# A change to a kernel

A Trainium2 kernel in raw Bass. Each change is traced through the code before it is run; then its result is given, and at the end why.

## The inputs

From the reference program:

~~~python
kernel_name = 'mk_conv_attn_hybrid_d2_conv_nchw128_r2_bd0cf8'
~~~

The reference program's inputs, by name, type and shape:

~~~text
x: float32 [16, 64, 56, 56]
L0_conv_w2: float32 [64, 64, 1, 3]
L0_conv_p6w: float32 [1, 64, 7, 1]
L0_conv_w7: float32 [64, 1, 1, 5]
L0_conv_w8: float32 [64, 1, 5, 5]
L0_conv_p9w: float32 [1, 1, 7, 64]
L1_attn_mask: bool [4, 2048]
L1_attn_wq_w: float32 [1024, 64]
L1_attn_wq_b: float32 [1024]
L1_attn_wk_w: float32 [1024, 64]
L1_attn_wk_b: float32 [1024]
L1_attn_wv_w: float32 [1024, 64]
L1_attn_wv_b: float32 [1024]
L1_attn_dense_w: float32 [64, 1024]
L1_attn_dense_b: float32 [64]
L1_ffn_gate_w: float32 [32, 64]
L1_ffn_gate_b: float32 [32]
L1_ffn_weight1: float32 [32, 65, 256]
L1_ffn_weight2: float32 [32, 257, 64]
~~~

## The kernel

This version passes the check below. Parts that the changes do not touch are left out, as marked.

~~~python
import math
import concourse.bass as bass
from concourse import mybir
from contextlib import ExitStack
F32, F16, BF16 = mybir.dt.float32, mybir.dt.float16, mybir.dt.bfloat16
ALU = mybir.AluOpType
ACT = mybir.ActivationFunctionType
AX = mybir.AxisListType
P = 128
IMAGES, C, H, W = 16, 64, 56, 56
S = H * W
PAIRS = IMAGES // 2
HEADS = 16
FEAT = HEADS * C
NCHUNK = FEAT // P
ROWS = 8
PIX = ROWS * W
NPIX = S // PIX
TILES = (S + P - 1) // P
LAST = S - (TILES - 1) * P
GROUP = 2 * PIX // P
GROUPS = [(g, min(GROUP, TILES - g)) for g in range(0, TILES, GROUP)]
NG = len(GROUPS)
SUB = PIX // 4
COLGROUP = 8
STEPS = 2 * NPIX
EXPERTS, HIDDEN = 32, 256
PADH, PITCH = H + 8, W + 6
GSIZE = 4 + PADH * PITCH + 8
PADH2, PADW2 = H + 6, W + 4
SPLIT = PITCH // 2
COLS = SPLIT + 6
HALFP = 2 * H
COLGROUPS = [(g, min(COLGROUP, COLS - g)) for g in range(0, COLS, COLGROUP)]
STRIP = 32
TURN = STRIP // 2
STRIPS = P // STRIP
KTILES = 2 * TILES
TAPS = [(8, k) for k in range(25)] + [(7, k) for k in (0, 1, 3, 4)]
POOL_UNITS = 3
POOL_PIECES = 25 * POOL_UNITS
DVE_PIECES = 25 * (NG - POOL_UNITS)
PIECES = DVE_PIECES + (len(TAPS) - 25) * NG
YT_TILES = [None, None, 0, 1]
SUM_TILES = [None, None, 1, 5]
STD_TILES = [None, None, 6, 10]
SCALE_TILES = [None, None, 8, 12]
SPLIT_TILES = [None, 0, 9, 13]
UTS_TILES = [None, 2, 12, 18]
DIAGONALS = 8
HALVES = (slice(0, C), slice(C, P))
CORR_SCALE = -1.0 / math.sqrt(S * 7 * C)
FIRST_TAPS = TAPS[:25 - DIAGONALS] + TAPS[25:]
FIRST_PIECES = len(FIRST_TAPS) * NG
STATS_TILE, MEAN_TILE, CENTRE_TILE, VAR_TILE, SPREAD_TILE, NORM_TILE = 3, 13, 13, 15, 16, 18
K_PIECES, FRONT_PIECES, Q_PIECES, DRAIN_PIECES = 1, PIECES, (1, 0, 0, 1), 1
PRODUCT_TILE, PRODUCT_SLOT, POOL_LAG = 20, 3, 4
TILE_PRODUCTS = KTILES - PRODUCT_TILE
SLOTS = 4 * STEPS
DEN_LAG, SUM_LAG, RECIP_LAG, COPY_LAG, RB_LAG, OUT_LAG, PARTS_LAG = 4, 5, 5, 9, 10, 11, 15
FOLD_SLOTS = {8 * n + (22 if n < NPIX - 2 else 20): n for n in range(NPIX)}
FRONT_SLOTS = {SLOTS + s: g for g, s in enumerate((1, 3, 5, 7))}
LN2_SLOTS = {31: 0, 47: 1, 61: 2, 69: 3}
ALL_SLOTS = 70
HIDING = 9
LN_EPS, GN_EPS, DEN_EPS = 1e-5, 1e-5, 1e-5
CONV_PARTS = [((2 * g * ROWS, (2 * g + 1) * ROWS), ROWS) for g in range(NG - 1)]
CONV_PARTS += [((H - ROWS, H - ROWS // 2), ROWS // 2)]
def slot_of_step(j, lag):
    return j >= lag and (j - lag) % 4 == 0 and (j - lag) // 4 < STEPS
def tile_rows(t):
    return LAST if t == TILES - 1 else P
class Signal:
    def __init__(self, sem, per_pair, setup=0, unit=1):
        self.sem, self.per, self.setup, self.unit = sem, per_pair, setup, unit
    def first(self, n):
        return self.sem, n * self.unit
    def at(self, pair, n):
        return self.sem, pair * (self.per * self.unit) + (self.setup + n) * self.unit
    def after(self, n):
        return self.sem, (self.setup + PAIRS * self.per + n) * self.unit
def program(nc, x, w2, p6w, w7, w8, p9w, wq_w, wq_b, wk_w, wk_b, wv_w, wv_b, dense_w, dense_b,
            gate_w, gate_b, weight1, weight2, ident_c, avg_c, cst_c, cs_c,
            out, t_keep, w_keep, o_keep, r_keep):
    ctx = ExitStack()
    with ctx:
        ctx.enter_context(nc.allow_non_contiguous_dma(reason="small weights"))
        def sb(name, shape, dtype=F32):
            return ctx.enter_context(nc.sbuf_tensor(name, shape, dtype))
        def signal(name, per_pair=0, setup=0, unit=1):
            return Signal(ctx.enter_context(nc.semaphore(name)), per_pair, setup, unit)
        arena = sb("arena", [P, S + GSIZE + PADH2 * PADW2])
        X = arena[:, 0:S]
        G = arena[:, S:S + GSIZE]
        def g_window(row, col, rows):
            at = 4 + row * PITCH + col
            return G[:, at:at + rows * PITCH].rearrange("p (h w) -> p h w", w=PITCH)[:, :, 0:W]
        T2 = arena[:, S + GSIZE:].rearrange("p (h w) -> p h w", w=PADW2)
        QSIZE = NCHUNK * PIX
        region = sb("region", [P, COLS * P + 2 * S])
        Q = [region[:, i * QSIZE:(i + 1) * QSIZE].rearrange("p (c n) -> p c n", n=PIX) for i in range(3)]
        UCOL = region[:, 0:COLS * P].rearrange("p (j c) -> p j c", c=P)
        un1 = region[:, 0:TILES * P]
        E = region[:, QSIZE:QSIZE + 2 * FEAT].rearrange("p (b f) -> p b f", b=2)
        AT = [region[:, QSIZE + (2 + i) * FEAT:QSIZE + (3 + i) * FEAT] for i in range(2)]
        KT = region[:, QSIZE + 4 * FEAT:QSIZE + 7 * FEAT].rearrange("p (b f) -> p b f", b=3)
        LG = region[0:C, COLS * P:COLS * P + S]
        WT = region[:, COLS * P:COLS * P + TILES * C].rearrange("p (t e) -> p t e", e=C)
        EW = region[0:C, COLS * P + S:COLS * P + 2 * S]
        Y = sb("Y", [P, S])
        un2 = sb("un2", [P, TILES * P])
        UN = {1: un1.rearrange("p (g c) -> p g c", c=C),
              2: un2[:, :].rearrange("p (g c) -> p g c", c=C)}
        UT = {1: un1.rearrange("p (t c) -> p t c", c=P), 2: un2[:, :].rearrange("p (t c) -> p t c", c=P)}
        SQ = sb("SQ", [P, 2 * GROUP, C])
        UHL = sb("UHL", [P, 2 * TILES, 2, C], F16)
        plane = sb("plane", [P, S])
        UTS = [plane[:, i * S // 2:(i + 1) * S // 2].bitcast(F16) for i in range(2)]
        U2 = plane[:, :]
        small = sb("small", [P, S])
        MW = [small[:, i * FEAT:(1 + i) * FEAT].rearrange("p (c o) -> p c o", o=P) for i in range(2)]
        KK = [small[:, 2 * FEAT + i * NCHUNK * STRIP:2 * FEAT + (i + 1) * NCHUNK * STRIP]
# ... lines 123 to 125 left out
        PRODUCT = [uhl.bitcast(F32)[:, i * 2 * PIX:(i + 1) * 2 * PIX] for i in range(3)]
        EQ = sb("EQ", [P, 2, 2, PIX])
        WKH, WKL, WQH, WQL = (sb(n, [P, FEAT], F16) for n in ("WKH", "WKL", "WQH", "WQL"))
        BD = sb("BD", [P, HEADS, P + 2])
# ... lines 130 to 133 left out
        RB = sb("RB", [P, 4, 2 * PIX])
        CST = sb("CST", [P, S])
        CS = sb("CS", [P, TILES, 2])
        IDN = sb("IDN", [P, P])
        IDH = sb("IDH", [P, P], F16)
        AVG = sb("AVG", [P, P])
        SEL = sb("SEL", [P, STRIP])
        FOLD = sb("FOLD", [P, C])
        GWT = sb("GWT", [P, C])
        BOTH = sb("BOTH", [P, C])
        UA = sb("UA", [P, 3, 2, C])
        DS = sb("DS", [P, PIX])
        OS = sb("OS", [P, 2, PIX])
        RR = sb("RR", [P, 2, SUB])
        PT = sb("PT", [C + 1, EXPERTS + 1, IMAGES])
        P6 = sb("P6", [P, 7])
        W8C = sb("W8C", [P, 25])
        W7C = sb("W7C", [P, 5])
        DBC = sb("DBC", [P, 1])
        GBC = sb("GBC", [C, 1])
        NEG1 = sb("NEG1", [P, 1])
        NEGH = sb("NEGH", [P, 1])
        BS = sb("BS", [P, NPIX, 6])
        MV = sb("MV", [P, 8])
        ST = sb("ST", [P, 2, 4, 2 * GROUP])
        MX = sb("MX", [C, 12])
        ps = {a: ctx.enter_context(nc.psum_tensor(f"ps_{a}", [P, 512 * (2 if a in "ABC" else 1)], F32))
              for a in "ABCDE"}
        turn = [0]
        def misc():
            turn[0] += 1
            return "ABC"[turn[0] % 3]
        def front_uses(first=0):
            return [(("t2", g), misc()) for g in range(first, NG)]
        def correlation_uses():
            return [(("ucol", g), misc()) for g in range(len(COLGROUPS))] + [("t3", "D")]
        def back_uses(routing):
            uses = [("t3t", "C"), (("conv", 0), "A"), (("conv", 1), "B"), (("yt", 0), "C"), (("conv", 2), "A"),
                    (("yt", 1), "B")]
            uses += [(("wt", 0), "C"), (("wt", 1), "B"), ("pool", "E")] if routing else []
            uses += [(("conv", 3), "C")] + ([("pool_turned", "E")] if routing else [])
            return uses + [(("uts", 0, 0), "D"), (("uts", 1, 0), "E")]
        def pair_uses(last):
            uses = []
            for k in range(KTILES):
                uses += [(("kp", k), "AB"[k % 2])]
                uses += [(("yt", YT_TILES.index(k)), "C")] if k in YT_TILES else []
                uses += [(("kv", 0, 0), "C")] if k == 2 else []
                if k in UTS_TILES:
                    uses += [(("uts", i, UTS_TILES.index(k)), "DE"[i]) for i in range(2)]
                uses += [("gmean", "E")] if k == MEAN_TILE and not last else []
                uses += [("gvar", "D")] if k == VAR_TILE and not last else []
                uses += [(("kv", 1, 0), "D"), (("kv", 1, 1), "E")] if k == TILES else []
            uses += [(("m", i, g), misc()) for i in range(2) for g in range(2)]
            for j in range(ALL_SLOTS):
                uses += [(("qp", *divmod(j, 4)), "AB"[j % 2])] if j < SLOTS else []
                uses += [(("fold", FOLD_SLOTS[j]), "E")] if j in FOLD_SLOTS else []
                uses += [(("yt2", LN2_SLOTS[j]), "BA"[j % 2])] if j in LN2_SLOTS else []
                uses += [(("rb", *divmod(j - COPY_LAG, 4)), "C")] if 0 <= j - COPY_LAG < SLOTS else []
                uses += [(("dsum", (j - SUM_LAG) // 4), "E")] if slot_of_step(j, SUM_LAG) else []
                uses += [(("den", (j - 2) // 4), "E")] if slot_of_step(j, 2) else []
                uses += [(("t2", FRONT_SLOTS[j]), "AB"[FRONT_SLOTS[j] % 2])] if j in FRONT_SLOTS and not last else []
                uses += [(("out", (j - OUT_LAG) // 4), "D")] if slot_of_step(j, OUT_LAG) else []
            uses += [] if last else correlation_uses()
            uses += [(("u2", g), misc()) for g in range(NG)]
            uses += [(("lg", g), misc()) for g in range(NG)]
            return uses + ([(("wt", g), misc()) for g in range(2)] + [("pool", "D"), ("pool_turned", "E")] if last
                           else back_uses(True))
        final_uses = [(("hid", 0), "A"), (("hid", 1), "B"), (("turn", 0), "C"), (("turn", 1), "A"), ("eo", "B")]
        final_uses += [(("add", q, n), "ABC"[(q * NPIX + n) % 3]) for q in range(PAIRS) for n in range(NPIX)]
        spans = {
            "setup": [(k, misc()) for k in ("wk", "wq", "wd", "vd", "w2", "gw")]
            + [("gmean", misc()), ("gvar", misc())] + front_uses() + correlation_uses() + back_uses(False),
            "loop": pair_uses(False), "last": pair_uses(True), "final": final_uses}
        order, base = {}, {}
        count = dict.fromkeys("ABCDE", 0)
        for span, uses in spans.items():
            base[span] = dict(count)
            for key, a in uses:
                count[a] += 1
                order[span, key] = (a, count[a] - base[span][a])
            if span == "loop":
                per_pair = {a: count[a] - base[span][a] for a in "ABCDE"}
                count = {a: base[span][a] + (PAIRS - 1) * per_pair[a] for a in "ABCDE"}
        filled_s = {a: signal(f"ps_{a}_filled") for a in "ABCDE"}
        emptied_s = {a: signal(f"ps_{a}_emptied") for a in "ABCDE"}
        spare = {a: int(a in "DE") for a in "ABCDE"}
        class Here:
            def __init__(self, span, pair=0):
                self.span, self.pair = span, pair
            def value(self, a, n):
                if self.span == "loop":
                    return self.pair * per_pair[a] + (base["loop"][a] + n)
                return base[self.span][a] + n
            def area(self, key):
                return ps[order[self.span, key][0]]
            def room(self, key):
                a, n = order[self.span, key]
                return emptied_s[a].sem, self.value(a, n - 1 + spare[a])
            def filled(self, key):
                a, n = order[self.span, key]
                return filled_s[a].sem, self.value(a, n)
            def emptied(self, key):
                a, n = order[self.span, key]
                return emptied_s[a].sem, self.value(a, n + spare[a])
            def all_emptied(self, keys):
                return list({order[self.span, k][0]: self.emptied(k) for k in keys}.values())
            def all_before(self, which="ABC"):
                return [(emptied_s[a].sem, self.value(a, spare[a])) for a in which]
            def fill(self, key):
                return filled_s[order[self.span, key][0]].sem, 1
            def empty(self, key):
                return emptied_s[order[self.span, key][0]].sem, 1
        def products_done(k, here):
            if k % TILES == TILES - 1:
                return here.filled(("kv", k // TILES, k // TILES))
            return kv_used.at(here.pair, k + 1 - k // TILES)
# ... lines 251 to 275 left out
        eq_ready = signal("eq_ready", 4 * STEPS)
# ... lines 277 to 296 left out
        WNAT = {n: v[:, 0:NCHUNK * P].rearrange("p (c s d) -> p c s d", s=2, d=C)
                for n, v in (("k", un2), ("q", region), ("v", plane))}
        WB = {n: v[:, NCHUNK * P:NCHUNK * P + NCHUNK] for n, v in (("k", un2), ("q", region), ("v", plane))}
        DN = Y[0:C, 0:FEAT]
        W2N = Y[:, FEAT:FEAT + 3 * C].rearrange("p (i k) -> p i k", k=3)
        W2B = Y[:, 1216:1216 + 3 * P].rearrange("p (k s i) -> p k s i", k=3, s=2)
        GWB = Y[0:C, 1600:1600 + P]
        P9N = Y[:, 1728:1728 + 7 * C].rearrange("p (k b) -> p k b", k=7)
        DIAG = region[:, COLS * P:COLS * P + DIAGONALS * C].rearrange("p (k c) -> p k c", c=C)
        WDT = Y[:, 2304:2304 + NCHUNK * C].rearrange("p (c o) -> p c o", o=C)
# ... lines 307 to 311 left out
        FOURS = EXPERTS // STRIPS
        HROWS = RB[:, :, :].rearrange("p b n -> p (b n)")[:, 0:FOURS * HIDDEN]
        HID = bd[:, 0:2 * FOURS * P].rearrange("p (g a b) -> p g a b", a=2, b=P)
        ONES = bd[0:1, 2 * FOURS * P:2 * FOURS * P + STRIP]
        EO = arena[:, 3 * S:3 * S + FOURS * C]
        OD = EQ[:, :, :, :].rearrange("p b c n -> p (b c n)")[:, 0:PAIRS * P].rearrange("p (q o) -> p q o", o=P)
        LAST_ORDER = [PAIRS - 1] + list(range(PAIRS - 1))
        lower, upper = slice(0, C), slice(C, P)
        ew = slice(COLS * P + S, COLS * P + 2 * S)
        rb = RB[:, :, :].rearrange("p b n -> p (b n)")
        LT = [Y[:, :], CST[:, :], small[:, 0:S], uhl.bitcast(F32)[:, 0:S], un2[:, 0:S], arena[:, S:2 * S],
              rb[:, 0:S], region[:, 0:S]]
        LW = [EW, region[upper, ew], plane[upper, :], plane[lower, :], arena[lower, 0:S],
              arena[upper, 2 * S:3 * S], arena[upper, 0:S], arena[lower, 2 * S:3 * S]]
        LFULL = [region[:, ew], region[:, ew], plane[:, :], plane[:, :], arena[:, 0:S],
                 arena[:, 2 * S:3 * S], arena[:, 0:S], arena[:, 2 * S:3 * S]]
        LDUE = [[1], [1], [2, 3], [3], [4, 6], [5, 7], [6], [7]]
        block = ctx.enter_context(nc.Block())
        @block.sync
        def _(sp):
# ... lines 332 to 354 left out
            def pair_of_images(here):
# ... lines 356 to 362 left out
                for s in range(STEPS):
# ... lines 364 to 368 left out
                    for h in range(2):
                        if s >= 1:
                            sp.wait_ge(*here.filled(("rb", s - 1, 2 * h + 1)))
                        for i in range(2):
                            at = HEADS * (s % 2) + NCHUNK * i + 4 * h
                            sp.dma_start(RB[HALVES[i], 2 * h:2 * h + 2, :].rearrange("p b n -> p (b n)"),
                                         bass.AP(r_keep.tensor, r_keep.offset + at * PIX,
                                                 [[0, C], [1, 4 * PIX]]))\
                                .then_inc(spread_loaded[h].sem, 16)
                sp.wait_ge(*here.emptied(("fold", NPIX - 1)))
                if here.span == "loop":
                    sp.dma_start(t_keep[bass.ds(pair * P, P), :], Y[:, :]).then_inc(t_stored.sem, 16)
# ... lines 381 to 386 left out
            def load_t(k):
                q = LAST_ORDER[k]
                sp.dma_start(LT[k], t_keep[q * P:(q + 1) * P, :]).then_inc(last_t[k - 1].sem, 16)
            def load_w(k):
                q = LAST_ORDER[k]
                sp.dma_start(LW[k], w_keep[q * C:(q + 1) * C, :]).then_inc(last_w[k - 1].sem, 16)
# ... lines 393 to 405 left out
            load_t(3)
            sp.wait_ge(*Here("last").emptied("pool_turned"))
            sp.dma_start(B2S, weight2[:, HIDDEN:HIDDEN + 1, :].rearrange("e a o -> a e o"))\
                .then_inc(w2_loaded.sem, 16)
            load_t(4)
            sp.wait_ge(*end.emptied(("hid", 1)))
            load_w(4)
            load_t(5)
            load_w(5)
            sp.wait_ge(*end.emptied("eo"))
            for j in range(STRIPS):
                sp.dma_start(o_keep.rearrange("i (g j) o -> j i g o", j=STRIPS)[j],
# ... lines 418 to 438 left out
        def _(pool):
# ... lines 440 to 452 left out
            def deviations(sums, std, pair, g, turn):
                pool.wait_ge(*sums.at(pair, g + 1))
                pool.tensor_scalar(ST[:, g % 2, 2, :], ST[:, g % 2, 1, :], 1.0 / C, LN_EPS, ALU.mult, ALU.add)\
                    .then_inc(variance.sem, 1)
                pool.wait_ge(*turn)
                pool.tensor_tensor(out=ST[:, g % 2, 3, :], in0=ST[:, g % 2, 2, :], op=ALU.pow,
                                   in1=NEGH[:, 0:1].broadcast_to([P, 2 * GROUP])).then_inc(std.sem, 1)
            def group_norm(here):
                pool.wait_ge(*here.emptied("gvar"))
                pool.tensor_tensor(out=MV[:, 7:8], in0=MV[:, 6:7], in1=NEGH[:, 0:1], op=ALU.pow)\
                    .then_inc(gn_scale.sem, 1)
            def pair_of_images(here):
                pair = here.pair
                def tap_sum(m):
                    cut = slice(m % POOL_UNITS * 2 * PIX, (m % POOL_UNITS + 1) * 2 * PIX)
                    if m >= POOL_UNITS:
                        pool.wait_ge(*pool_taps.at(pair + 1, m - POOL_UNITS + 1))
                    pool.wait_ge(*product_ready.at(pair + 1, m + 1))
                    pool.tensor_tensor(out=X[:, cut], in0=X[:, cut], in1=PRODUCT[m % 3],
                                       op=ALU.add).then_inc(pool_taps.sem, 1)
                for k in range(KTILES):
                    i, t = divmod(k, TILES)
                    if i == 0 and t % GROUP == 0:
                        pool.wait_ge(*un1_ready.at(pair, t // GROUP + 1))
# ... lines 477 to 503 left out
            pair_of_images(Here("last", PAIRS - 1))
            pool.wait_ge(*Here("last").emptied("pool_turned"))
            pool.memset(OD, 0.0).then_inc(od_zeroed.sem, 1)
        @block.scalar
        def _(act):
            act.wait_ge(*zeroed.first(1))
            act.wait_ge(*loaded.first(1))
            def front(here, groups):
                for g in groups:
                    key, (parts, rows) = ("t2", g), CONV_PARTS[g]
                    act.wait_ge(*here.filled(key))
                    for b, row in enumerate(parts):
                        for i in range(2):
                            src = here.area(key)[HALVES[i ^ b], i * 512:i * 512 + rows * W]
                            ins = act.activation(T2[HALVES[i], 3 + row:3 + row + rows, 2:2 + W],
                                                 src.rearrange("p (h w) -> p h w", w=W), ACT.Copy)
                    ins.then_inc(*here.empty(key))
            def tokens(here, which, g):
                key, (t, m) = ({1: "yt", 2: "yt2"}[which], g), GROUPS[g]
                act.wait_ge(*here.filled(key))
                src = here.area(key)[:, 0:m * P].rearrange("p (t c) -> p t c", c=P)
                full = m if g < NG - 1 else m - 1
                ins = act.activation(UT[which][:, t:t + full, :], src[:, 0:full], ACT.Copy)
                if full < m:
                    ins = act.activation(UT[which][0:LAST, t + full, :], src[0:LAST, full], ACT.Copy)
                ins.then_inc(*here.empty(key))
            def high_part(pair, g):
                t, m = GROUPS[g]
                act.wait_ge(*un1_ready.at(pair, g + 1))
                act.activation(UHL[:, 2 * t:2 * t + 2 * m, 0, :], UN[1][:, 2 * t:2 * t + 2 * m, :], ACT.Copy)\
                    .then_inc(u_high.sem, 1)
            def split_tokens(here, g):
                for i in range(2):
                    key, (t, m) = ("uts", i, g), GROUPS[g]
                    n = min(S - t * P, m * P)
                    act.wait_ge(*here.filled(key))
                    act.activation(UTS[i][:, t * P:t * P + n], here.area(key)[:, 0:512].bitcast(F16)[:, 0:n],
                                   ACT.Copy).then_inc(*here.empty(key))
            def routing_weights(here):
                for g in range(2):
                    key, m = ("wt", g), (16 if g == 0 else TILES - 16)
                    act.wait_ge(*here.filled(key))
                    src = here.area(key)[:, 0:m * C].rearrange("p (t e) -> p t e", e=C)
                    full = m if g == 0 else m - 1
                    ins = act.activation(WT[:, 16 * g:16 * g + full, :], src[:, 0:full], ACT.Copy)
                    if full < m:
                        ins = act.activation(WT[0:LAST, 16 * g + full, :], src[0:LAST, full], ACT.Copy)
                    ins.then_inc(*here.empty(key))
            def pool_sums(here):
                act.wait_ge(*here.filled("pool"))
                act.activation(OS[:, 1, 0:P], here.area("pool")[:, 0:P], ACT.Copy).then_inc(*here.empty("pool"))
            def pooled(here):
                act.wait_ge(*here.filled("pool_turned"))
                for i in range(2):
                    ins = act.activation(
                        PT[0:C, 0:EXPERTS, bass.ds(2 * here.pair + i, 1)].rearrange("p e a -> p (e a)"),
                        here.area("pool_turned")[0:C, i * EXPERTS:(i + 1) * EXPERTS], ACT.Copy)
                ins.then_inc(*here.empty("pool_turned"))
            def columns(here):
                for g, (j, m) in enumerate(COLGROUPS):
                    key = ("ucol", g)
                    act.wait_ge(*here.filled(key))
                    act.activation(UCOL[0:HALFP, j:j + m, :],
                                   here.area(key)[0:HALFP, 0:m * P].rearrange("p (j c) -> p j c", c=P),
                                   ACT.Copy).then_inc(*here.empty(key))
# ... lines 569 to 582 left out
            def shares(here):
                act.wait_ge(*lmax_ready.at(here.pair, 1))
                act.activation(EW, LG, ACT.Exp, bias=MX[:, 8:9], accum_out=MX[:, 9:10])\
                    .then_inc(exp_ready.sem, 1)
                act.wait_ge(*l2_ready.at(here.pair, 1))
                act.activation(L2, L2, ACT.Exp, bias=MX[:, 8:9]).then_inc(exp_ready.sem, 1)
            def tap_product(here, pair, m):
                g, k = m % POOL_UNITS, m // POOL_UNITS
                if m == 0:
                    act.wait_ge(*g_ready.at(pair, 1))
                if m >= 3:
                    act.wait_ge(*pool_taps.at(pair, m - 2))
                act.activation(PRODUCT[m % 3].rearrange("p (h w) -> p h w", w=W),
                               g_window(2 * g * ROWS + 2 * (k // 5), 2 * (k % 5) - 4, 2 * ROWS),
                               ACT.Copy, scale=W8C[:, k:k + 1]).then_inc(product_ready.sem, 1)
            def spread_out(here, s, cc):
                key = ("rb", s, cc)
                act.wait_ge(*spread_loaded[cc // 2].at(here.pair, s + 1))
                act.wait_ge(*here.room(key))
                act.activation(here.area(key)[:, :].rearrange("p (c n) -> p c n", c=2)[:, :, 0:PIX],
                               RB[:, cc].rearrange("p (c n) -> p c n", c=2), ACT.Copy)\
                    .then_inc(*here.fill(key))
            def products_out(here, i):
                for b in range(1 + i):
                    key = ("kv", i, b)
                    wide = FEAT // (1 + i)
                    act.wait_ge(*here.filled(key))
                    act.activation(AT[i][:, b * wide:(b + 1) * wide], here.area(key)[:, 0:wide], ACT.Copy)\
                        .then_inc(*here.empty(key))
            def pair_of_images(here):
                pair = here.pair
                for k in range(KTILES):
                    r = tile_rows(k % TILES)
                    act.wait_ge(*here.filled(("kp", k)))
                    act.activation(E[0:r, k % 2], here.area(("kp", k))[0:r, :], ACT.Exp,
                                   bias=NEG1[0:r, 0:1]).then_inc(e_ready.sem, 1)
                    if k in YT_TILES:
                        tokens(here, 1, YT_TILES.index(k))
                    if k in SPLIT_TILES[2:]:
                        high_part(pair, SPLIT_TILES.index(k))
                    if k in UTS_TILES:
                        split_tokens(here, UTS_TILES.index(k))
                    if here.span == "loop" and k >= PRODUCT_TILE:
                        tap_product(here, pair + 1, k - PRODUCT_TILE)
                    if k == TILES + 2:
                        products_out(here, 0)
                products_out(here, 1)
                for j in range(ALL_SLOTS):
                    if j < SLOTS:
                        key = ("qp", *divmod(j, 4))
                        act.wait_ge(*here.filled(key))
                        act.activation(EQ[:, j % 2], here.area(key)[:, :]
                                       .rearrange("p (c n) -> p c n", c=2)[:, :, 0:PIX],
                                       ACT.Exp, bias=NEG1[:, 0:1]).then_inc(eq_ready.sem, 1)
                    if here.span == "loop" and PRODUCT_SLOT <= j < PRODUCT_SLOT + POOL_PIECES - TILE_PRODUCTS:
                        tap_product(here, pair + 1, TILE_PRODUCTS + j - PRODUCT_SLOT)
                    if j in LN2_SLOTS and j >= SLOTS:
                        tokens(here, 2, LN2_SLOTS[j])
                    if 0 <= j - COPY_LAG < SLOTS:
                        spread_out(here, *divmod(j - COPY_LAG, 4))
                    if j in LN2_SLOTS and j < SLOTS:
                        tokens(here, 2, LN2_SLOTS[j])
                    if here.span == "loop" and j in FRONT_SLOTS:
                        front(here, [FRONT_SLOTS[j]])
                if here.span == "loop":
                    columns(here)
                for g, (t, m) in enumerate(GROUPS):
                    key, n = ("u2", g), min(S - t * P, m * P)
                    act.wait_ge(*here.filled(key))
                    act.activation(U2[:, t * P:t * P + n], here.area(key)[:, 0:n], ACT.Copy)\
                        .then_inc(*here.empty(key))
                for g in range(NG):
                    key = ("lg", g)
                    act.wait_ge(*here.filled(key))
                    for n in range(2 * g, min(2 * g + 2, NPIX)):
                        ins = act.activation(LG[:, n * PIX:(n + 1) * PIX], here.area(key)[HALVES[n % 2], 0:PIX],
                                             ACT.Identity, bias=GBC[:, 0:1])
                    ins.then_inc(*here.empty(key))
                if here.span == "loop":
                    back(here, pair + 1, True)
                else:
                    shares(here)
                    routing_weights(here)
                    pool_sums(here)
                    pooled(here)
            start = Here("setup")
            act.wait_ge(*zeroed.first(2))
            front(start, range(NG))
            columns(start)
            back(start, 0, False)
            for pair in range(PAIRS - 1):
                pair_of_images(Here("loop", pair))
            pair_of_images(Here("last", PAIRS - 1))
            end = Here("final")
            for b in range(2):
                key, wide = ("hid", b), FOURS // 2 * HIDDEN
# ... lines 679 to 682 left out
        def _(dve):
            links = [0]
            now = [vstep.first]
            def link(ins):
                links[0] += 1
                ins.then_inc(vstep.sem, 1)
                dve.wait_ge(*now[0](links[0]))
# ... lines 690 to 744 left out
            def group_norm(pair, n):
                if n == 0:
                    dve.wait_ge(*x_loaded.at(pair, 1))
                dve.bn_stats(out=BS[:, n, :], in_=X[:, n * PIX:(n + 1) * PIX]).then_inc(stats.sem, 1)
                if n == NPIX - 1:
                    dve.wait_ge(*stats.at(pair, NPIX))
                    dve.bn_aggr(out=MV[:, 0:2], in_=BS[:, :, :]).then_inc(gn_mean.sem, 1)
            def group_norm_variance(here):
                dve.wait_ge(*here.filled("gmean"))
                link(dve.tensor_copy(MV[:, 2:3], here.area("gmean")[:, 0:1]))
                link(dve.tensor_tensor(out=MV[:, 3:4], in0=MV[:, 0:1], in1=MV[:, 2:3], op=ALU.subtract))
                link(dve.tensor_tensor(out=MV[:, 4:5], in0=MV[:, 3:4], in1=MV[:, 3:4], op=ALU.mult))
                dve.tensor_tensor(out=MV[:, 5:6], in0=MV[:, 4:5], in1=MV[:, 1:2], op=ALU.add)\
                    .then_inc(*here.empty("gmean"))
            def group_norm_spread(here):
                dve.wait_ge(*here.filled("gvar"))
                dve.tensor_scalar(MV[:, 6:7], here.area("gvar")[:, 0:1], GN_EPS, None, ALU.add)\
                    .then_inc(*here.empty("gvar"))
            def group_norm_apply(pair):
                dve.wait_ge(*gn_scale.at(pair, 1))
                dve.tensor_scalar(g_window(4, 0, H), X.rearrange("p (h w) -> p h w", w=W),
                                  MV[:, 2:3], MV[:, 7:8], ALU.subtract, ALU.mult).then_inc(g_ready.sem, 1)
            piece = [0]
            def depthwise(here, pair, count, limit=PIECES):
                first = here.span == "setup"
                end = min(piece[0] + count, FIRST_PIECES if first else limit)
                for m in range(piece[0], end):
# ... lines 772 to 791 left out
                    else:
                        window, w = T2[:, row + 3:row + rows + 3, k:k + W], W7C
                        if k == 0:
                            dve.wait_ge(*here.emptied(("t2", g)))
                    chunk = X[:, row * W:(row + rows) * W].rearrange("p (h w) -> p h w", w=W)
                    dve.scalar_tensor_tensor(out=chunk, in0=window, scalar=w[:, k:k + 1], in1=chunk,
# ... lines 798 to 830 left out
            def norm_part(here, which, sums, g, part):
# ... lines 832 to 834 left out
                if part == 0:
                    dve.wait_ge(*here.emptied(({1: "yt", 2: "yt2"}[which], g)))
                    link(dve.tensor_reduce(out=st[:, 0], in_=u, axis=AX.X, op=ALU.add))
                    link(dve.tensor_scalar(st[:, 3], st[:, 0], 1.0 / C, None, ALU.mult))
# ... lines 839 to 846 left out
            def norm_sums(here, which, sums, g):
                for part in range(4):
                    norm_part(here, which, sums, g, part)
            def norm_scale(which, std, pair, g):
                t, m = GROUPS[g]
                u = UN[which][:, 2 * t:2 * t + 2 * m, :]
                st = ST[:, g % 2, :, 0:2 * m]
                dve.wait_ge(*std.at(pair, g + 1))
                return dve.tensor_tensor(out=u, in0=u, op=ALU.mult,
                                         in1=st[:, 3].unsqueeze(2).broadcast_to([P, 2 * m, C]))
            def norm1_scale(pair, g):
                t, m = GROUPS[g]
                link(norm_scale(1, ln1_std, pair, g))
                dve.memset(UN[1][:, 2 * t:2 * t + 2 * m, C - 1:C], 1.0).then_inc(un1_ready.sem, 1)
            def low_part(pair, g):
                t, m = GROUPS[g]
                dve.wait_ge(*u_high.at(pair, g + 1))
                dve.tensor_tensor(out=UHL[:, 2 * t:2 * t + 2 * m, 1, :], op=ALU.subtract,
                                  in0=UN[1][:, 2 * t:2 * t + 2 * m, :],
                                  in1=UHL[:, 2 * t:2 * t + 2 * m, 0, :]).then_inc(u_split.sem, 1)
            def routing(here):
                for w in here.all_emptied([("lg", g) for g in range(NG)]):
                    dve.wait_ge(*w)
                if here.span == "loop":
                    dve.wait_ge(*pool_taps.at(here.pair + 1, POOL_PIECES))
                link(dve.max(out=MX[:, 0:8], in_=LG))
                dve.tensor_scalar(MX[:, 8:9], MX[:, 0:1], -1.0, None, ALU.mult).then_inc(lmax_ready.sem, 1)
                dve.match_replace(out=L2, in_to_replace=MX[:, 0:8], in_values=LG, imm_value=LOW)\
                    .then_inc(l2_ready.sem, 1)
            def shares(here):
                dve.wait_ge(*exp_ready.at(here.pair, 2))
                link(dve.tensor_tensor(out=EW, in0=EW, in1=L2, op=ALU.subtract))
                link(dve.reciprocal(MX[:, 10:11], MX[:, 9:10]))
                dve.tensor_scalar(EW, EW, MX[:, 10:11], None, ALU.mult).then_inc(w_ready.sem, 1)
# ... lines 881 to 902 left out
            def k_features(here, k):
                r, key = tile_rows(k % TILES), ("kp", k)
                dve.wait_ge(*e_ready.at(here.pair, k + 1))
                if k == 0:
                    dve.wait_ge(*w_stored.at(here.pair, 0))
                if k >= 3:
                    dve.wait_ge(*products_done(k - 3, here))
                dve.scalar_tensor_tensor(out=KT[0:r, k % 3], in0=E[0:r, k % 2], scalar=1.0,
                                         in1=here.area(key)[0:r, :], op0=ALU.min, op1=ALU.max)\
                    .then_inc(*here.empty(key))
            def head_matrices(here, i):
                for g in range(2):
                    key = ("m", i, g)
                    dve.wait_ge(*here.filled(key))
                    m = here.area(key)[:, :].rearrange("p (c n) -> p c n", n=256)
                    dve.tensor_copy(MW[i][:, 4 * g:4 * g + 4, :], m[:, :, 0:P])
                    for hh in range(2):
                        for cs in range(2):
                            half = slice(hh * C, (hh + 1) * C)
                            ins = dve.tensor_copy(KK[i][half, 4 * g:4 * g + 4, cs * TURN + 2 * g + hh],
                                                  m[half, :, P + cs])
                    ins.then_inc(*here.empty(key))
            def q_features(here, s, cc):
                n, key = 4 * s + cc, ("qp", s, cc)
                dve.wait_ge(*eq_ready.at(here.pair, n + 1))
                if s >= 3:
                    dve.wait_ge(*(here.filled(("out", s - 3)) if cc == 3
                                  else q_used.at(here.pair, 3 * (s - 3) + cc + 1)))
                dve.scalar_tensor_tensor(
                    out=Q[s % 3][:, 2 * cc:2 * cc + 2, :], in0=EQ[:, cc % 2], scalar=1.0,
                    in1=here.area(key)[:, :].rearrange("p (c n) -> p c n", c=2)[:, :, 0:PIX],
                    op0=ALU.min, op1=ALU.max).then_inc(*here.empty(key))
            def q_scale(here, s, cc):
                key = ("rb", s, cc)
                q = Q[s % 3][:, 2 * cc:2 * cc + 2, :]
                dve.wait_ge(*here.filled(key))
                dve.tensor_tensor(out=q, in0=q, op=ALU.mult,
                                  in1=here.area(key)[:, :].rearrange("p (c n) -> p c n", c=2)[:, :, 0:PIX])\
                    .then_inc(*here.empty(key))
            def den_parts(here, s):
                n = s // 2
                dve.wait_ge(*here.filled(("den", s)))
                dve.tensor_tensor(out=DS[:, :], in0=here.area(("den", s))[:, 0:PIX],
                                  in1=CST[:, n * PIX:(n + 1) * PIX], op=ALU.mult)\
                    .then_inc(*here.empty(("den", s)))
            def den_guard(here, s):
                dve.wait_ge(*here.filled(("dsum", s)))
                dve.tensor_scalar(RR[:, 0], here.area(("dsum", s))[:, 0:SUB], DEN_EPS, None, ALU.add)\
                    .then_inc(*here.empty(("dsum", s)))
            def den_reciprocal(here, s):
                dve.wait_ge(*here.emptied(("dsum", s)))
                if s >= 1:
                    dve.wait_ge(*recip_stored.at(here.pair, s))
                dve.reciprocal(RR[:, 1], RR[:, 0]).then_inc(recip_ready.sem, 1)
            def out_parts(here, s):
                n = s // 2
                dve.wait_ge(*here.filled(("out", s)))
                dve.tensor_tensor(out=OS[:, s % 2], in0=here.area(("out", s))[:, 0:PIX],
                                  in1=CST[:, n * PIX:(n + 1) * PIX], op=ALU.mult)\
                    .then_inc(*here.empty(("out", s)))
            def out_residual(here, n):
                cut = slice(n * PIX, (n + 1) * PIX)
                dve.wait_ge(*here.filled(("fold", n)))
                dve.scalar_tensor_tensor(out=Y[:, cut], in0=here.area(("fold", n))[:, 0:PIX],
                                         scalar=DBC[:, 0:1], in1=Y[:, cut], op0=ALU.add, op1=ALU.add)\
                    .then_inc(*here.empty(("fold", n)))
            def pair_of_images(here):
# ... lines 970 to 992 left out
                for j in range(ALL_SLOTS):
                    if slot_of_step(j, PARTS_LAG):
                        out_parts(here, (j - PARTS_LAG) // 4)
                    if 1 <= j <= SLOTS:
                        q_features(here, *divmod(j - 1, 4))
                    if 0 <= j - RB_LAG < SLOTS:
                        q_scale(here, *divmod(j - RB_LAG, 4))
                    if j in FOLD_SLOTS:
                        out_residual(here, FOLD_SLOTS[j])
# ... lines 1002 to 1012 left out
                    if conv:
                        depthwise(here, pair + 1, Q_PIECES[j % 4], DVE_PIECES) if j < SLOTS + POOL_LAG else \
                            depthwise(here, pair + 1, DRAIN_PIECES)
                norm_sums(here, 2, ln2_sums, NG - 1)
# ... lines 1017 to 1057 left out
        def _(pe):
# ... lines 1059 to 1070 left out
            pe.wait_ge(*prepared.first(4))
            pe.wait_ge(*start.emptied("wd"))
            pe.wait_ge(*start.room("vd"))
            for h in range(HEADS):
# ... lines 1075 to 1086 left out
            pe.transpose(start.area("gw")[:, 0:C], GWB, IDN[0:C, 0:C]).then_inc(*start.fill("gw"))
            pe.wait_ge(*start.emptied("gw"))
            def group_norm(here, pair, key):
                pe.wait_ge(*(gn_mean.at(pair, 1) if key == "gmean" else here.emptied("gmean")))
                pe.wait_ge(*here.room(key))
                column = MV[:, 0:1] if key == "gmean" else MV[:, 5:6]
                pe.matmul(here.area(key)[:, 0:1], AVG[:, :], column, start=True, stop=True)\
                    .then_inc(*here.fill(key))
# ... lines 1095 to 1108 left out
            def columns(here):
                for g, (j, m) in enumerate(COLGROUPS):
                    key = ("ucol", g)
                    pe.wait_ge(*here.room(key))
                    for a in range(m):
                        at = 4 + 4 * PITCH + j + a
                        ins = pe.transpose(here.area(key)[0:HALFP, a * P:(a + 1) * P],
                                           G[:, at:at + (HALFP - 1) * SPLIT + 1:SPLIT], IDN[:, :])
                    ins.then_inc(*here.fill(key))
                for w in here.all_emptied([("ucol", g) for g in range(len(COLGROUPS))]):
                    pe.wait_ge(*w)
                pe.wait_ge(*here.room("t3"))
            def correlations(here, first, end):
                for j in range(first, end):
                    for half in HALVES:
                        ins = pe.matmul(here.area("t3")[half, 0:4 * C], UCOL[0:HALFP, j, half],
                                        UCOL[0:HALFP, j:j + 7:2, half], start=j == 0, stop=j == SPLIT - 1)
                if end == SPLIT:
                    ins.then_inc(*here.fill("t3"))
            def turned_correlations(here):
                pe.wait_ge(*here.emptied("t3"))
                pe.wait_ge(*here.room("t3t"))
                for i in range(3):
                    for half in HALVES:
                        ins = pe.matmul(here.area("t3t")[half, i * C:(i + 1) * C], OS[half, 0, i * C:(i + 1) * C],
                                        IDN[half, half], start=True, stop=True)
                ins.then_inc(*here.fill("t3t"))
            def conv(here, g):
# ... lines 1137 to 1139 left out
                def quarters(weights, window, start, stop):
                    for b, row in enumerate(parts):
                        for i in range(2):
                            ins = pe.matmul(here.area(key)[HALVES[i ^ b], i * 512:i * 512 + rows * W],
                                            weights[HALVES[i]], window(row)[HALVES[i]], start=start, stop=stop)
                    return ins
# ... lines 1146 to 1149 left out
                if g == 0:
                    pe.wait_ge(*here.emptied("t3t"))
                    for w in here.all_emptied([("t2", m) for m in range(NG)]):
                        pe.wait_ge(*w)
# ... lines 1154 to 1157 left out
            def to_tokens(here, which, g):
                key, (t, m) = ({1: "yt", 2: "yt2"}[which], g), GROUPS[g]
                pe.wait_ge(*here.room(key))
                for a in range(m):
                    r, at = tile_rows(t + a), (t + a) * P
                    ins = pe.transpose(here.area(key)[0:r, a * P:(a + 1) * P], Y[:, at:at + r], IDN[:, :])
                ins.then_inc(*here.fill(key))
            def split_tokens(here, pair, g):
                pe.wait_ge(*u_split.at(pair, g + 1))
                for i in range(2):
                    key, (t, m) = ("uts", i, g), GROUPS[g]
                    pe.wait_ge(*here.room(key))
                    half = here.area(key)[:, 0:512].bitcast(F16)
                    for a in range(m):
                        r = tile_rows(t + a)
                        ins = pe.transpose(half[:, a * P:a * P + r],
                                           UHL[0:r, 2 * (t + a) + i].rearrange("p s c -> p (s c)"), IDH[0:r, 0:r])
                    ins.then_inc(*here.fill(key))
            def routing_weights(here):
                pe.wait_ge(*w_ready.at(here.pair, 1))
                for g in range(2):
                    key = ("wt", g)
                    pe.wait_ge(*here.room(key))
                    for t in range(16 * g, min(16 * g + 16, TILES)):
                        r = tile_rows(t)
                        ins = pe.transpose(here.area(key)[0:r, t % 16 * C:(t % 16 + 1) * C],
                                           EW[:, t * P:t * P + r], IDN[0:C, 0:C])
                    ins.then_inc(*here.fill(key))
            def pool_tokens(here):
                for w in here.all_emptied([("wt", 0), ("wt", 1)]):
                    pe.wait_ge(*w)
                pe.wait_ge(*here.room("pool"))
                for t in range(TILES):
                    r, half = tile_rows(t), HALVES[t % 2]
                    ins = pe.matmul(here.area("pool")[half, 0:P], WT[0:r, t, :], UT[2][0:r, t, :],
                                    start=t < 2, stop=t >= TILES - 2)
                ins.then_inc(*here.fill("pool"))
            def pool_turned(here):
                pe.wait_ge(*here.emptied("pool"))
                pe.wait_ge(*here.room("pool_turned"))
                for i in range(2):
                    half, experts = HALVES[i], slice(i * EXPERTS, (i + 1) * EXPERTS)
                    ins = pe.matmul(here.area("pool_turned")[0:C, experts], OS[:, 1, half],
                                    BOTH[:, experts], start=True, stop=True)
                ins.then_inc(*here.fill("pool_turned"))
            def back(here, pair, routing):
# ... lines 1204 to 1206 left out
                for g in (0, 1):
                    pe.wait_ge(*here.emptied(("conv", g)))
                    to_tokens(here, 1, g)
                    if g == 0:
# ... lines 1211 to 1218 left out
            def k_project(here, k):
                key, (i, t) = ("kp", k), divmod(k, TILES)
                r = tile_rows(t)
                if i == 0 and t in [g for g, _ in GROUPS[1:]]:
# ... lines 1223 to 1231 left out
            def k_products(here, k):
                i, t = divmod(k, TILES)
                r = tile_rows(t)
                if t == 0:
                    for b in range(1 + i):
                        pe.wait_ge(*here.room(("kv", i, b)))
                pe.wait_ge(*here.emptied(("kp", k)))
                pe.wait_ge(*ua_ready.at(here.pair, k + 1))
                for n in range(2):
# ... lines 1241 to 1249 left out
            def head_matrices(here, i):
                for b in range(1 + i):
                    pe.wait_ge(*here.emptied(("kv", i, b)))
                for g in range(2):
                    key = ("m", i, g)
                    pe.wait_ge(*here.room(key))
                    for h in range(8 * g, 8 * g + 8):
                        c = h // 2 % 4
                        half = slice(h % 2 * C, (h % 2 + 1) * C)
                        ins = pe.matmul(here.area(key)[half, c * 256:c * 256 + P + 2],
                                        AT[i][:, h * C:(h + 1) * C], BD[:, h, :], start=True, stop=True)
                    ins.then_inc(*here.fill(key))
            def q_project(here, s, cc):
                n, i = divmod(s, 2)
                key = ("qp", s, cc)
                pe.wait_ge(*here.room(key))
                for a in range(2):
                    c = 2 * cc + a
                    for m, w in enumerate((WQH, WQL)):
                        ins = pe.matmul(here.area(key)[:, a * 512:a * 512 + PIX], w[:, c * P:(c + 1) * P],
                                        UTS[i][:, n * PIX:(n + 1) * PIX], start=m == 0, stop=m == 1)
                ins.then_inc(*here.fill(key))
            def q_denominators(here, s, g):
                key, i = ("den", s), s % 2
                if g == 0:
                    pe.wait_ge(*here.room(key))
                    if s < 2:
                        for w in here.all_emptied([("m", i, 0), ("m", i, 1)]):
                            pe.wait_ge(*w)
                for w in here.all_emptied([("qp", s, 2 * g), ("qp", s, 2 * g + 1)]):
                    pe.wait_ge(*w)
                for j in range(STRIPS):
# ... lines 1282 to 1286 left out
            def q_sums(here, s):
                key = ("dsum", s)
                pe.wait_ge(*here.emptied(("den", s)))
                pe.wait_ge(*here.room(key))
                for q in range(STRIPS):
                    ins = pe.matmul(here.area(key)[q * STRIP:(q + 1) * STRIP, 0:SUB], SEL[:, :],
                                    DS[:, q * SUB:(q + 1) * SUB], start=True, stop=True)
                ins.then_inc(*here.fill(key))
            def q_output(here, s, cc):
                key, i = ("out", s), s % 2
                if cc == 0:
                    pe.wait_ge(*here.room(key))
                pe.wait_ge(*here.emptied(("rb", s, cc)))
                for c in (2 * cc, 2 * cc + 1):
                    ins = pe.matmul(here.area(key)[:, 0:PIX], MW[i][:, c, :], Q[s % 3][:, c, :],
                                    start=c == 0, stop=c == NCHUNK - 1)
                if cc == 3:
                    ins.then_inc(*here.fill(key))
                else:
                    ins.then_inc(q_used.sem, 1)
            def q_fold(here, n):
                key = ("fold", n)
                pe.wait_ge(*here.emptied(("out", 2 * n + 1)))
                pe.wait_ge(*here.room(key))
                for i in range(2):
                    ins = pe.matmul(here.area(key)[i * C:(i + 1) * C, 0:PIX], FOLD[:, :], OS[:, i],
                                    start=True, stop=True)
                ins.then_inc(*here.fill(key))
            def pair_of_images(here):
# ... lines 1316 to 1333 left out
                for j in range(ALL_SLOTS):
                    if j < SLOTS:
                        q_project(here, *divmod(j, 4))
                    if j in FOLD_SLOTS:
                        q_fold(here, FOLD_SLOTS[j])
                    if j in LN2_SLOTS:
                        pe.wait_ge(*here.emptied(("fold", min(2 * LN2_SLOTS[j] + 1, NPIX - 1))))
                        to_tokens(here, 2, LN2_SLOTS[j])
                    if slot_of_step(j, SUM_LAG):
                        q_sums(here, (j - SUM_LAG) // 4)
                    if here.span == "loop" and j in FRONT_SLOTS:
                        front(here, pair + 1, [FRONT_SLOTS[j]])
                    if 0 <= j - OUT_LAG < SLOTS:
                        q_output(here, *divmod(j - OUT_LAG, 4))
                    if slot_of_step(j, DEN_LAG):
                        q_denominators(here, (j - DEN_LAG) // 4, 1)
# ... lines 1350 to 1389 left out
            pe.wait_ge(*w1_loaded.after(1))
            pe.wait_ge(*Here("last").emptied("pool_turned"))
            for b in range(2):
                key = ("hid", b)
# ... lines 1394 to 1401 left out
            for b in range(2):
                key = ("turn", b)
                pe.wait_ge(*end.emptied(("hid", b)))
                pe.wait_ge(*end.room(key))
                for n in range(FOURS):
# ... lines 1407 to 1409 left out
            for b in range(2):
                pe.wait_ge(*end.emptied(("turn", b)))
            pe.wait_ge(*ones_ready.after(1))
            pe.wait_ge(*w2_loaded.after(1))
# ... lines 1414 to 1434 left out
VSETUP = 50
VLOOP = 44
LOW = -3.0e38
_INS = ["x", "L0_conv_w2", "L0_conv_p6w", "L0_conv_w7", "L0_conv_w8", "L0_conv_p9w", "L1_attn_wq_w",
# ... lines 1439 to 1453 left out
def kernel(**inputs):
# ... lines 1455 to 1463 left out
    for name, a in arrays.items():
        args.append(nc.dram_tensor(name, a.shape, mybir.dt.from_np(a.dtype), kind="ExternalInput").ap())
    args.append(nc.dram_tensor("out", (IMAGES, C, H, W), F32, kind="ExternalOutput").ap())
    args.append(nc.dram_tensor("t_keep", (IMAGES * C, S), F32, kind="Internal").ap())
    args.append(nc.dram_tensor("w_keep", (IMAGES * EXPERTS, S), F32, kind="Internal").ap())
    args.append(nc.dram_tensor("o_keep", (IMAGES, EXPERTS, C), F32, kind="Internal").ap())
    args.append(nc.dram_tensor("r_keep", (2 * HEADS, PIX), F32, kind="Internal").ap())
# ... lines 1471 to 1474 left out
~~~

## The check

Each version is built for the chip and then run in the instruction-level simulator with its race detector on. The run must end, and the outputs must be finite and agree with the reference within bounds. A version can fail by a data race, a semaphore race, a deadlock, NaN or inf, wrong values, a read of memory that it has not written, or a refusal by the build. The simulator fills memory that was never written with NaN and refuses most reads of bytes that still belong to an earlier tile.

## Change 1, to the kernel above

~~~diff
--- before.py
+++ after.py
@@ -62,6 +62,8 @@
 FRONT_SLOTS = {SLOTS + s: g for g, s in enumerate((1, 3, 5, 7))}
 LN2_SLOTS = {31: 0, 47: 1, 61: 2, 69: 3}
 ALL_SLOTS = 70
+EARLY_AREAS = "ABCABC"
+DRAIN_AREAS = {57: "B", 59: "A", 61: "B", 63: "A"}
 HIDING = 9
 LN_EPS, GN_EPS, DEN_EPS = 1e-5, 1e-5, 1e-5
 CONV_PARTS = [((2 * g * ROWS, (2 * g + 1) * ROWS), ROWS) for g in range(NG - 1)]
@@ -186,10 +188,10 @@
                 uses += [(("kv", 1, 0), "D"), (("kv", 1, 1), "E")] if k == TILES else []
             uses += [(("m", i, g), misc()) for i in range(2) for g in range(2)]
             for j in range(ALL_SLOTS):
-                uses += [(("qp", *divmod(j, 4)), "AB"[j % 2])] if j < SLOTS else []
+                uses += [(("qp", *divmod(j, 4)), EARLY_AREAS[j] if j < 6 else "AB"[j % 2])] if j < SLOTS else []
                 uses += [(("fold", FOLD_SLOTS[j]), "E")] if j in FOLD_SLOTS else []
                 uses += [(("yt2", LN2_SLOTS[j]), "BA"[j % 2])] if j in LN2_SLOTS else []
-                uses += [(("rb", *divmod(j - COPY_LAG, 4)), "C")] if 0 <= j - COPY_LAG < SLOTS else []
+                uses += [(("rb", *divmod(j - COPY_LAG, 4)), DRAIN_AREAS.get(j, "C"))] if 0 <= j - COPY_LAG < SLOTS else []
                 uses += [(("dsum", (j - SUM_LAG) // 4), "E")] if slot_of_step(j, SUM_LAG) else []
                 uses += [(("den", (j - 2) // 4), "E")] if slot_of_step(j, 2) else []
                 uses += [(("t2", FRONT_SLOTS[j]), "AB"[FRONT_SLOTS[j] % 2])] if j in FRONT_SLOTS and not last else []
~~~

### Trace

1. Hunk 1 adds `EARLY_AREAS = "ABCABC"` and `DRAIN_AREAS = {57: "B", 59: "A", 61: "B", 63: "A"}`. Hunk 2 moves the `qp` keys of slots 0 to 5 from A,B,A,B,A,B to A,B,C,A,B,C. It also moves four `rb` keys off C. Touched: PSUM areas A, B, C, their filled and emptied semaphores, and whatever leaned on the old alternation.

2. Numbers: S = 3136, PIX = 448, NPIX = 7, STEPS = 14, SLOTS = 56. The moved `rb` keys have j - 9 = 48, 50, 52, 54, so (12,0), (12,2), (13,0), (13,2). A, B and C are all 1024 fp32 wide, so two 448-column halves at 0 and 512 fit. `misc()` is not called for these keys, so no other area shifts.

3. Does the new use order match the issue order in the drain? Area A after qp 54: t2(0) at 57, rb(12,2) at 59, yt2(2) then t2(2) at 61, rb(13,2) at 63, yt2(3) at 69. Area B after qp 55: rb(12,0), t2(1), rb(13,0), t2(3).

4. Can these wait in a circle? rb(12,0) needs qp 55 emptied, which DVE does at j = 56. t2(1) needs rb(12,0) emptied, by `q_scale` at j = 58. rb(12,2) needs t2(0) emptied, done by ACT itself at 57. yt2(2) needs rb(12,2), emptied by DVE at 60. At 61 ACT runs `tokens`, then `spread_out`, then `front`, and each waits on earlier work. rb(13,2) needs t2(2), emptied by ACT at 61. No cycle appears in the printed lines. In the last pair the t2 keys vanish and the chains only shorten.

5. Does the refill of RB stay ordered? SP waits `here.filled(("rb", s - 1, 2 * h + 1))`; odd keys stay on C. For s = 13 that count no longer includes rb(12,0), but ACT issues it before rb(12,1), and the Trainium skill's PSUM page calls ScalarE's queue strict FIFO. This is not the main concern.

6. Is PSUM safe for the early slots? C goes qp 2, qp 5, then rb(0,0) at j = 9. `room` has `spare` 0 for A, B and C, so each fill waits for the preceding use to be emptied. qp 3 waits for qp 0, qp 4 for qp 1, qp 5 for qp 2, qp 6 for qp 3, qp 7 for qp 4. rb(0,0) waits for qp 5. Each fill follows the previous empty, so the semaphore counts also stay ordered.

7. What protects EQ? It is `sb("EQ", [P, 2, 2, PIX])`, two slots. ACT writes `EQ[:, j % 2]`; DVE reads `EQ[:, cc % 2]` in `q_features`. The read is announced only by `.then_inc(*here.empty(key))`. ACT's sole wait before writing is `act.wait_ge(*here.filled(key))`. Under the old areas qp j shared an area with qp j - 2, so filled(qp j) implied that q_features(j - 2) had finished. EQ reuse therefore hung on the A/B alternation.

8. Trip j = 2 now: ACT waits for filled(qp 2) on C. PE's `q_project` waits only for `here.room(key)`, the emptying of C's use before the query slots. qp 0 and qp 1 are just issued ahead of it. In the printed PE loop at j = 0 and 1 no fold (first key 20 or later), no yt2 (31), no `q_sums` (5), no `q_output` (11) and no second-half denominators (4) occur. So nothing there waits for qp 0 to be emptied.

9. Could ACT be held otherwise? `tap_product` starts at `PRODUCT_SLOT` = 3, and `spread_out` at 9. ACT's pair body is printed in full, and has nothing else before j = 2. Thus the write of `EQ[:, 0]` for qp 2 and DVE's read of `EQ[:, 0]` for qp 0 have no ordering: the first eq_ready releases the read, and nothing carries its end back to ACT.

10. Do later trips differ? j = 4: area B waits for qp 1, while EQ[0] needs qp 2 read. j = 6: A waits for qp 3, while EQ[0] needs qp 4 read. Odd slots may be covered by `q_denominators`, whose first-half call is in left-out lines. At j = 8, A waits for qp 6, which restores the rule. A middle trip such as j = 30 is fine.

11. The left-out remainder of PE's slot body follows `q_project` in each slot; its contents are not guessed, and the forecast rests on the printed waits. The drain moves hold up. The early rotation gives three PSUM areas to a two-slot SBUF buffer and drops its write-after-read order at slot 2 of the first pair. The race detector is expected to report EQ, ACT write against DVE read, before any value is compared.

Verdict before the run: it fails with a data race (chance of passing: 6 in 100).

### Result

The version failed with a data race.

~~~text
RaceCondition: Single-core race (core 0)
WRITE(EQ) without proper synchronization with prior op READ(EQ) which is DVE instruction #317, but this WRITE is only synchronized with DVE instructions through #316.
Prior Instruction I-9801 : DVE TensorScalarPtr wait:S[eq_ready]>=1 out=[dt.float32@region_set:[[11008, 128], [1, 896]]] in=[dt.float32@EQ_set:[[1792, 128], [1, 896]], 1, dt.float32@ps_A_set:[[1024, 128], [512, 2], [1, 448]]] op0=AluOpType.min reverse0=False op1=AluOpType.max reverse1=False apply_transpose=False is_tensor_scalar_addr=False is_scalar_tensor_tensor=True is_tensor_tensor_scan=False negate_second_output=False  update:S[ps_A_emptied]++1
Current Instruction I-4431 : ACT Activation wait:S[ps_C_filled]>=14 out=[dt.float32@EQ_set:[[1792, 128], [1, 896]]] in=[dt.float32@ps_C_set:[[1024, 128], [512, 2], [1, 448]], dt.float32@NEG1_set:[[1, 128], [1, 1]], 1, 0] func=ActivationFunctionType.Exp  update:S[eq_ready]++1
~~~

## Trying a fix

Steps 7 to 9 found this fault: ACT I-4431, waiting only for ps_C_filled>=14, writes EQ for query 2, while DVE I-9801, #317, reads EQ for query 0 and announces it on ps_A_emptied. ACT needs that emptying; step 10's later early slots need it too.

~~~diff
--- before.py
+++ after.py
@@ -634,4 +634,6 @@
                         key = ("qp", *divmod(j, 4))
                         act.wait_ge(*here.filled(key))
+                        if j >= 2:
+                            act.wait_ge(*here.emptied(("qp", *divmod(j - 2, 4))))
                         act.activation(EQ[:, j % 2], here.area(key)[:, :]
                                        .rearrange("p (c n) -> p c n", c=2)[:, :, 0:PIX],
~~~

Every EQ slot now waits for the DVE read two queries back, whichever PSUM area held it. DVE makes that read at its slot j - 1, needing only earlier ACT work, so no new circle appears; later increments of the same semaphore follow its room wait. The remaining risk is the four moved `rb` keys, whose RB refill leans on ACT order, and left-out lines that used the old alternation. The printed waits favour a pass. Chance of passing: 88 in 100.

The patched version passed the check.

The pass confirms that the wait clears the EQ race. It was not run on a chip, and no run tested the `rb` moves alone. The patch cures the fault and keeps both rotations; ACT's early writes again wait on DVE's reads. From j = 8 the wait repeats the area order. "Every EQ slot" is too wide: `if j >= 2` skips two. "Needing only earlier ACT work" omits PE's `q_used` or `out` counts from s = 3.

## Why change 1 failed

The deciding rule is that a new write of a buffer slot must be ordered after another engine's last read of the slot, by the writer's own wait or by a chain of waits through other engines. It comes from the code and the message. Before the change, PE's `here.room(key)` supplied that order: a fill on A or B followed the emptying of the query two back, and ACT inherited it.

The Trainium skill's overview calls unsynchronised concurrent access to one memory a real hazard, so a chip could read overwritten exponentials if DVE lagged; no run here shows whether it would.

The trace in hindsight. The forecast was right, by the true cause; steps 7 to 9 decided it and hold. Recounted, the gaps at j = 2 and 4 stand, and j = 8 is covered by qp 6. Step 10's waits for j = 6 are rightly read, but it overlooks `q_sums` at slot 5. That wait on den 0 covers qp 4's read if DVE issues `den_parts` for step 0 after `q_features` of qp 4, which rests on left-out lines, so the gap stays open in print.

Step 10 leaves odd slots open because the first-half `q_denominators` call is left out. Slot 5 was closable from print: at slot 4 the second-half call waits for qp 3. Slots 3 and 7 rest on the left-out call.

The failing run settles the EQ race at j = 2. The patched version also leaves the drain moves and step 5's RB doubt standing without a report in the simulator, which settles nothing about the chip.

To carry over. When a change moves work to other PSUM areas, check every buffer whose reuse was ordered only through the old areas' counts.
